# One graph-attention layer with linear-attention mixing and a routed feed-forward block

A Trainium2 kernel in raw Bass, and a series of changes to it. Each change is traced through the code, then its result is given.

The kernel runs seven phases, each a block of engine programs ordered by explicit semaphores, over 6250 nodes in 49 blocks and 100000 edges cut into 832 steps of 128. The aggregate phase takes 52 turns of 16 steps: GpSimd gathers value rows into `VG` by the indices in `m.IDX`, and ScalarE puts the edge weights into `EX` and into the last columns of `WV`. VectorE multiplies six of a turn's eight row pairs into `WV` and ScalarE multiplies pairs 3 and 7. TensorE then multiplies one-hot tiles by `WV` into four PSUM banks, and VectorE adds each bank into `ACC`. In the same turns the mixing branch is projected and normalised block by block, with `z_` semaphores between SyncE, ScalarE, TensorE and VectorE.

## The inputs

The reference program's inputs, by name, type and shape:

~~~text
x: float32 [6250, 256]
src: int32 [100000]
dst: int32 [100000]
L0_gnn_Wq: float32 [256, 256]
L0_gnn_Wk: float32 [256, 256]
L0_gnn_Wv: float32 [256, 256]
L0_gnn_Wo: float32 [256, 256]
L0_gnn_gamma: float32 [256]
L0_gnn_beta: float32 [256]
L0_mix_Wqkv: float32 [256, 768]
L0_mix_Wout: float32 [256, 256]
L0_mix_gamma: float32 [256]
L0_ffn_attention_mask: float32 [8, 1, 1, 512]
L0_ffn_wr: float32 [256, 1]
L0_ffn_br: float32 [1]
L0_ffn_w1: float32 [256, 1024]
L0_ffn_b1: float32 [1024]
L0_ffn_w2: float32 [1024, 256]
L0_ffn_b2: float32 [256]
~~~

## The kernel

This version passes the check below. Parts that the changes do not touch are left out, as marked.

~~~python
from contextlib import ExitStack
import numpy as np
import concourse.bass as bass
from concourse import mybir
F32 = mybir.dt.float32
I32 = mybir.dt.int32
ALU = mybir.AluOpType
ACT = mybir.ActivationFunctionType
AX = mybir.AxisListType.X
P = 128
N, D = 6250, 256
E = 100000
HEADS, DH = 8, 32
FF = 4 * D
NB = -(-N // P)
NLAST = N - (NB - 1) * P
TILES = -(-E // P)
ELAST = E - (TILES - 1) * P
GROUP = 16
STEPS = -(-(TILES + NB - 1) // GROUP) * GROUP
TURNS = STEPS // GROUP
SROWS = -(-STEPS // P)
CHUNKS = P // HEADS
CLEN = STEPS * P // CHUNKS
SCALE = float(DH) ** -0.5
KEEP = max(1, N // 2) - 1
EPS = 1e-5
BIG = 1e30
VW = D + 2
AW = D + HEADS
# ... lines 31 to 36 left out
    def inc(self, ins):
        ins.then_inc(self.sem, 1)
        self.n += 1
    def wait(self):
        self.eng.wait_ge(self.sem, self.now())
    def link(self, ins):
        self.inc(ins)
        self.wait()
# ... lines 45 to 51 left out
def ds(start, size):
    return bass.ds(start, size)
def blocks_of(nc, m, engine, i, h):
    return nc.values_load_multi_w_load_instructions(
        m.BT[0:1, ds(i * GROUP + 8 * h, 8)], engines=bass.OrderedEngineSet([engine]), min_val=0, max_val=NB - 1,
        skip_runtime_bounds_check_because="a block is a sum of NB - 1 comparisons")[1]
def half_rows(d, i, h):
    return d[:, :].rearrange("h (s e) -> s h e", e=P)[ds((i * 2 + h) * (GROUP // 2), GROUP // 2), :, :]
def setup_phase(nc, m, a):
    X = m.R1[:, 0:NB * D].rearrange("p (b c) -> p b c", b=NB)
# ... lines 62 to 66 left out
    ENDI, ENDF = take(SROWS, I32), take(SROWS)
    BELOW = take(SROWS * NB).rearrange("p (r b) -> p r b", r=SROWS)
    CUT, BLK, START = take(NB), take(NB), take(NB)
    SID, BF, TF, OFF = (take(SROWS) for _ in range(4))
    TI, BI = take(SROWS, I32), take(SROWS, I32)
    PADI = take(P, I32)
    PASSED = take(SROWS * NB).rearrange("p (r b) -> p r b", r=SROWS)
    DROW, SROW, KEY, MASK, MASK2 = (take(SROWS * P).rearrange("p (r e) -> p r e", r=SROWS) for _ in range(5))
    DINT, SINT = (take(SROWS * P, I32).rearrange("p (r e) -> p r e", r=SROWS) for _ in range(2))
    last1 = lambda v: v.rearrange("p (r o) -> p r o", o=1)
    FULL = TILES - 1
    PARTS = 7
    each = NB // PARTS
    with ExitStack() as ctx:
        sem = lambda n: m.sem(n)
        PT = ctx.enter_context(nc.psum_tensor("PT", [P, 4, 512], F32))
        PC = ctx.enter_context(nc.psum_tensor("PC", [P, 512], F32))
# ... lines 84 to 92 left out
        def _(sp):
            sp.wait_ge(end_set, 1)
            ends = a.dst[0:FULL * P].rearrange("(t e) -> t e", e=P)[:, P - 1:P]
            whole = FULL // P
            for r in range(whole + 1):
                n = min(P, FULL - r * P)
                sp.dma_start(ENDI[0:n, r:r + 1], ends[r * P:r * P + n, :],
                             allow_slow_non_contiguous=True).then_inc(end_in, 16)
            for k in range(PARTS - 1):
                sp.dma_start(X[:, k * each:(k + 1) * each, :],
                             a.x[k * each * P:(k + 1) * each * P, :].rearrange("(b p) c -> p b c", p=P)).then_inc(x_in[k], 16)
            k = PARTS - 1
            sp.dma_start(X[:, k * each:NB - 1, :],
                         a.x[k * each * P:(NB - 1) * P, :].rearrange("(b p) c -> p b c", p=P)).then_inc(x_in[k], 16)
            sp.wait_ge(x_zeroed, 1)
            sp.dma_start(X[0:NLAST, NB - 1, :], a.x[(NB - 1) * P:N, :]).then_inc(x_in[k], 16)
            sp.wait_ge(table_known, 1)
            for r in range(SROWS):
                n = min(P, STEPS - r * P)
                sp.dma_start(m.step_block[r * P:r * P + n].rearrange("(p o) -> p o", o=1),
                             BI[0:n, r:r + 1]).then_inc(table_out, 16)
                sp.dma_start(m.rel_rows[r * P:r * P + n, :], DROW[0:n, r, :]).then_inc(table_out, 16)
                sp.dma_start(m.key_rows[r * P:r * P + n, :], KEY[0:n, r, :]).then_inc(table_out, 16)
            sp.wait_ge(table_out, 48 * SROWS)
            sp.dma_start(m.BT[:, :], m.step_block[:].rearrange("(o s) -> o s", o=1)).then_inc(table_out, 16)
            sp.wait_ge(table_out, 48 * SROWS + 16)
# ... lines 119 to 181 left out
        def _(pe):
            pe.wait_ge(counted, 1)
            pe.wait_ge(made, 10)
            nc.tensor.matmul(PC[:, 0:NB], m.ones[:, :], CUT, start=True, stop=True).then_inc(counted, 1)
            pe.wait_ge(table_known, 1)
            for q, rows in enumerate((DROW, SROW)):
                for r in range(SROWS):
                    n = min(P, STEPS - r * P)
                    nc.tensor.transpose(PT[:, 2 * q + r // 4, (r % 4) * P:(r % 4) * P + n], rows[0:n, r, :],
                                        m.ident[0:n, 0:n]).then_inc(turned, 1)
# ... lines 192 to 236 left out
def projection_phase(nc, m, a):
    X = m.R1[:, 0:NB * D]
    QB = m.R2[:, 0:NB * D]
    XN = m.slots[:, 0:2 * D].rearrange("p (u c) -> p u c", u=2)
    XT = m.slots[:, 512:512 + 2 * D].rearrange("p (u k t) -> p u k t", u=2, k=2)
    KS = m.slots[:, 1024:1024 + 2 * D].rearrange("p (u c) -> p u c", u=2)
    MK = m.slots[:, 1536:1536 + 2 * D].rearrange("p (u c) -> p u c", u=2)
    TOP = m.slots[:, 2048:2048 + D]
    TOPT = m.slots[:, 2304:2306]
    DIAG = m.slots[:, 2560:2560 + D].rearrange("p (k c) -> p k c", k=2)
    last = NB // 2
    with ExitStack() as ctx:
        sem = lambda n: [m.sem(f"{n}{u}") for u in range(2)]
        PX = ctx.enter_context(nc.psum_tensor("PX", [P, 2, 512], F32))
        PP = ctx.enter_context(nc.psum_tensor("PP", [P, 2, 2, 512], F32))
# ... lines 252 to 259 left out
        def _(sp):
            def store(i, u):
                sp.wait_ge(xn_made[u], i + 1)
                sp.dma_start(m.xn_d[rows(i, u), :], XN[:, u, :]).then_inc(x_stored[u], 16)
                sp.wait_ge(xt_made[u], i + 1)
                sp.dma_start(m.xt_d[rows(i, u), :], turned_rows(XT[:, u, :, :])).then_inc(x_stored[u], 16)
            def free(i, u):
                sp.wait_ge(x_stored[u], (i + 1) * 32)
                sp.sem_inc(x_free[u], 1)
            for u in range(2):
                sp.sem_inc(x_free[u], 1)
            store(0, 0)
            store(0, 1)
            free(0, 0)
            with sp.Fori(1, last) as i:
                store(i, 0)
                free(i - 1, 1)
                store(i, 1)
                free(i, 0)
            store(last, 0)
            sp.wait_ge(x_stored[0], (last + 1) * 32)
            sp.wait_ge(x_stored[1], last * 32)
# ... lines 282 to 320 left out
            def turn(i, u):
                pe.wait_ge(xn_made[u], i + 1)
                for k in range(2):
                    ins = nc.tensor.transpose(PX[:, u, k * P:(k + 1) * P], XN[:, u, k * P:(k + 1) * P], m.ident[:, :])
                ins.then_inc(turned[u], 1)
# ... lines 326 to 354 left out
        def _(dve):
            t = Tally(dve, chain)
            def normalise(i, u, first=False):
# ... lines 358 to 361 left out
                nc.vector.tensor_scalar(XN[:, u, :], X[:, ds(b * D, D)], m.stat[:, ds(b, 1), 0], m.rstd[:, ds(b, 1)],
                                        ALU.subtract, ALU.mult).then_inc(xn_made[u], 1)
            def maximum(i, u, n=P):
                dve.wait_ge(copied[u], i * 3 + 3)
                t.wait()
                t.inc(nc.vector.tensor_tensor(TOP[0:n, :], TOP[0:n, :], MK[0:n, u, :], ALU.max))
                t.wait()
                dve.sem_inc(maxed[u], 1)
            t.link(nc.vector.memset(TOP, -BIG))
# ... lines 371 to 388 left out
def score_phase(nc, m, a):
    QB = m.R2[:, 0:NB * D]
    KG = m.slots.rearrange("p (j c) -> p j c", j=GROUP)
# ... lines 392 to 395 left out
    OH = take(16 * P).rearrange("p (h j e) -> p h j e", h=2, j=8)
    PR = take(1024).rearrange("p (g c) -> p g c", g=2)
    SC = take(P).rearrange("p (h n) -> p h n", h=2)
    ST = take(2 * P)[0:P // 2].rearrange("p (h e) -> p h e", h=2)
    XT = take(D).rearrange("p (k t) -> p k t", k=2)
    MK = take(D)
    VQ = take(2 * D)
    MV = take(2 * P + 2).rearrange("p (k w) -> p k w", k=2)
    KX = take(D)
    QM = take(D)
    QR = take(2 * HEADS).rearrange("p (s h) -> p s h", s=2)
    SUM = take(2 * P + 2).rearrange("p (k w) -> p k w", k=2)
    SAME, RDEN = take(P), take(2)
    CTX, CTXT = (take(2 * P).rearrange("p (k c) -> p k c", k=2) for _ in range(2))
    MIX = NB
    with ExitStack() as ctx:
        sem = lambda n: m.sem(n)
        PQ = ctx.enter_context(nc.psum_tensor("PQ", [P, 4, 512], F32))
        PT = ctx.enter_context(nc.psum_tensor("PTS", [P, 512], F32))
        PM = ctx.enter_context(nc.psum_tensor("PMX", [P, 2, 512], F32))
        PC = ctx.enter_context(nc.psum_tensor("PCX", [P, 512], F32))
# ... lines 417 to 435 left out
        def _(sp):
            def load(i, h):
                sp.dma_start(OH[:, h, :, :], m.rel_rows[ds((i * 2 + h) * 8, 8), :].rearrange("(o s) e -> o s e", o=1)
                             .broadcast_to([P, 8, P])).then_inc(rel_in[h], 16)
            def load_block(i):
                sp.dma_start(XT.rearrange("p k t -> p (k t)"), m.xt_d[rows(i), :]).then_inc(xt_in, 16)
                sp.dma_start(MK, m.mk_d[rows(i), :]).then_inc(mk_in, 16)
            def turn(i, store, then):
                sp.wait_ge(q_out[3], i * 2 + 1)
                load(i + 1, 0)
                if store:
                    sp.wait_ge(vq_made, i + 1)
                    sp.dma_start(m.v_d[rows(i), :], VQ[:, 0:D]).then_inc(v_stored, 16)
                if then:
                    sp.wait_ge(projected, i + 1)
                    sp.wait_ge(k_sub, i + 1)
                    load_block(i + 1)
                sp.wait_ge(q_out[3], i * 2 + 2)
                load(i + 1, 1)
                if store:
                    sp.wait_ge(q_made, i + 1)
                    sp.dma_start(m.qs_d[rows(i), :], QM).then_inc(qs_stored, 16)
            load(0, 0)
            load(0, 1)
# ... lines 460 to 467 left out
        @block.gpsimd
        def _(pool):
            nc.gpsimd.memset(SAME, 0.0).then_inc(same, 1)
            for g in range(P // DH):
                pool.wait_ge(same, g + 1)
                nc.gpsimd.memset(SAME[g * DH:(g + 1) * DH, g * DH:(g + 1) * DH], 1.0).then_inc(same, 1)
            def gather(i, first):
                for h in range(2):
                    pool.wait_ge(idx_made[h], i + 1)
                    for j in range(8 * h, 8 * h + 8):
                        if j % 2 == 0 and not first:
                            pool.wait_ge(mulled, i * 8 + j // 2 - 7)
                        if j % 2 == 0:
                            pool.sem_inc(passed, 1)
                        nc.gpsimd.indirect_dma_start(
                            out=KG[:, j, :], out_offset=None, in_=m.k_d[:, :],
                            in_offset=bass.IndirectOffsetOnAxis(ap=m.IDX[:, j:j + 1], axis=0)).then_inc(k_in[j], 16)
            gather(0, True)
            with pool.Fori(1, TURNS) as i:
                gather(i, False)
        @block.scalar
        def _(act):
            def store(i, h, first):
                act.wait_ge(turned[h], i + 1)
                if not first:
                    act.wait_ge(stored[h], i * 16)
                nc.scalar.activation(ST[:, h, :], PT[0:P // 2, h * P:(h + 1) * P], ACT.Copy).then_inc(copied[h], 1)
                act.wait_ge(copied[h], i + 1)
                act.dma_start(half_rows(m.score_d, i, h), ST[:, h, :]).then_inc(stored[h], 16)
            def mix(i, n, first):
                act.wait_ge(k_sub, i + 1)
                nc.scalar.activation(KX[0:n, :], KX[0:n, :], ACT.Exp).then_inc(k_exp, 1)
                act.wait_ge(projected, i + 1)
                if not first:
                    act.wait_ge(v_stored, i * 16)
                    act.wait_ge(q_sub, i + 0)
                nc.scalar.activation(VQ, PM[:, 0, :], ACT.Copy).then_inc(vq_made, 1)
                if not first:
                    act.wait_ge(ctx_out, i + 0)
                nc.scalar.activation(MV[:, :, 0:P], PM[:, 1, 0:D].rearrange("p (k c) -> p k c", k=2), ACT.Copy).then_inc(mv_made, 1)
                act.wait_ge(q_sub, i + 1)
                nc.scalar.activation(QM, QM, ACT.Exp).then_inc(q_exp, 1)
# ... lines 510 to 523 left out
            for h in range(2):
                act.wait_ge(stored[h], 16 * TURNS)
        @block.tensor
        def _(pe):
            def turn(i, h, first):
                pe.wait_ge(scored, i * 8 + 4 * h + 4)
                if h == 1:
                    pe.wait_ge(copied[0], i + 1)
                elif not first:
                    pe.wait_ge(copied[1], i + 0)
                pe.sem_inc(passed, 1)
                nc.tensor.transpose(PT[0:P // 2, h * P:(h + 1) * P], SC[:, h, :], m.ident[:, :]).then_inc(turned[h], 1)
# ... lines 536 to 554 left out
            def expand(i, first, n):
                for j in range(GROUP):
# ... lines 557 to 562 left out
                    if j % 2 == 0 and (g >= 4 or not first):
                        pe.wait_ge(mulled, i * 8 + g - 3)
                    ins = nc.tensor.matmul(PQ[:, g % 4, (j % 2) * D:(j % 2 + 1) * D], OH[:, j // 8, j % 8, :],
                                           QB[:, ds(block_of[j % 8] * D, D)], start=True, stop=True)
# ... lines 567 to 590 left out
        def _(dve):
# ... lines 592 to 594 left out
            def hots(i, h):
                dve.wait_ge(rel_in[h], (i + 1) * 16)
                nc.vector.tensor_scalar(OH[:, h, :, :], OH[:, h, :, :], m.iota_col[:, 0:1], None, ALU.is_equal).then_inc(hot[h], 1)
            def index(i, h):
                nc.vector.tensor_copy(m.IDX[:, 8 * h:8 * h + 8], m.SRC[:, ds(i * GROUP + 8 * h, 8)]).then_inc(idx_made[h], 1)
            def multiply(i, g, first):
                dve.wait_ge(q_out[g % 4], i * 2 + g // 4 + 1)
                dve.wait_ge(k_in[2 * g], (i + 1) * 16)
                dve.wait_ge(k_in[2 * g + 1], (i + 1) * 16)
                if g >= 2 or not first:
                    dve.wait_ge(scored, i * 8 + g - 1)
                nc.vector.tensor_tensor(PR[:, g % 2, :], PQ[:, g % 4, :], KG[:, 2 * g:2 * g + 2, :].rearrange("p j c -> p (j c)"),
                                        ALU.mult).then_inc(mulled, 1)
            def add_up(i, g, first):
                dve.wait_ge(mulled, i * 8 + g + 1)
                if g % 4 == 0 and not first:
                    dve.wait_ge(turned[g // 4], i + 0)
                nc.vector.tensor_reduce(SC[:, g // 4, (g % 4) * 2 * HEADS:(g % 4 + 1) * 2 * HEADS],
                                        PR[:, g % 2, :].rearrange("p (n d) -> p n d", d=DH), AX, ALU.add).then_inc(scored, 1)
            def mix(i, g, first):
                if g == 0:
                    dve.wait_ge(mk_in, i * 16 + 16)
                    if not first:
                        dve.wait_ge(ctx_out, i + 0)
                    nc.vector.tensor_tensor(KX, MK, m.TOPB[:, :], ALU.subtract).then_inc(k_sub, 1)
                if g == 3:
                    dve.wait_ge(vq_made, i + 1)
                    t.link(nc.vector.tensor_reduce(QR[:, 0, :], head(VQ[:, D:2 * D]), AX, ALU.max))
                    if not first:
                        dve.wait_ge(qs_stored, i * 16)
                    nc.vector.tensor_tensor(head(QM), head(VQ[:, D:2 * D]), over(QR[:, 0, :]), ALU.subtract).then_inc(q_sub, 1)
                if g == 5:
                    dve.wait_ge(q_exp, i + 1)
# ... lines 628 to 636 left out
            def turn(i, first, last, block):
                for g in range(8):
                    multiply(i, g, first)
                    if g == 1:
                        hots(i, 1)
                    if g:
                        add_up(i, g - 1, first)
                    if g == 4 and not last:
                        index(i + 1, 0)
                    if g == 5 and not last:
                        hots(i + 1, 0)
                    if block:
                        mix(i, g, first)
                add_up(i, 7, first)
                if not last:
                    index(i + 1, 1)
# ... lines 653 to 665 left out
            for k in range(2):
                t.inc(nc.vector.reciprocal(RDEN[:, k:k + 1], SUM[:, k, P:P + 1]))
            t.wait()
            dve.wait_ge(same, P // DH + 1)
            for k in range(2):
                nc.vector.scalar_tensor_tensor(out=CTX[:, k, :], in0=SUM[:, k, 0:P], scalar=RDEN[:, k:k + 1], in1=SAME,
# ... lines 672 to 676 left out
def softmax_phase(nc, m, a):
    S, KEY = m.R1[:, 0:CLEN], m.R1[:, CLEN:2 * CLEN]
    CUT, M = m.R2[:, 0:CLEN + 1], m.R2[:, CLEN + 1:2 * CLEN + 1]
    END = m.slots[:, 1024:1028]
    ENDS = m.slots[:, 1088:1088 + 4 * CHUNKS]
    MSK = m.slots[:, 1280:1280 + 2 * CHUNKS]
    TOP = m.slots[:, 1344:1346]
    with ExitStack() as ctx:
# ... lines 685 to 689 left out
        def _(sp):
            for h in range(HEADS):
                sp.dma_start(KEY[h * CHUNKS:(h + 1) * CHUNKS, :],
                             m.key_rows[:, :].rearrange("s e -> (s e)").rearrange("(c l) -> c l", c=CHUNKS)).then_inc(key_in, 16)
            sp.dma_start(S, m.score_d[:, :].rearrange("h (c l) -> (h c) l", c=CHUNKS)).then_inc(s_in, 16)
            sp.wait_ge(end_made, 2)
            sp.dma_start(m.end_d[:, :], END).then_inc(end_out, 16)
            sp.wait_ge(end_out, 16)
            for h in range(HEADS):
                sp.dma_start(ENDS[h * CHUNKS:(h + 1) * CHUNKS, :],
                             m.end_d[h * CHUNKS:(h + 1) * CHUNKS, :].rearrange("c k -> (c k)").rearrange("(o n) -> o n", o=1)
                             .broadcast_to([CHUNKS, 4 * CHUNKS])).then_inc(ends_in, 16)
            sp.wait_ge(exped, 1)
            sp.dma_start(m.ex_d[:, :].rearrange("h (c l) -> (h c) l", c=CHUNKS), S).then_inc(ex_out, 16)
            sp.wait_ge(ex_out, 16)
        @block.scalar
        def _(act):
            act.wait_ge(diff, 1)
            nc.scalar.activation(S, S, ACT.Exp, scale=SCALE).then_inc(exped, 1)
        @block.vector
        def _(dve):
            t = Tally(dve, chain)
            dve.wait_ge(key_in, 16 * HEADS)
            t.inc(nc.vector.memset(CUT[:, 0:1], -BIG))
            t.inc(nc.vector.memset(CUT[:, CLEN:CLEN + 1], -BIG))
            t.link(nc.vector.tensor_tensor(CUT[:, 1:CLEN], KEY[:, 1:CLEN], KEY[:, 0:CLEN - 1], ALU.not_equal))
            t.link(nc.vector.tensor_scalar(CUT[:, 1:CLEN], CUT[:, 1:CLEN], -BIG, None, ALU.mult))
            dve.wait_ge(s_in, 16)
            t.link(nc.vector.tensor_tensor_scan(M, CUT[:, 0:CLEN], S, -BIG, ALU.add, ALU.max))
            t.link(nc.vector.tensor_tensor_scan(M[:, ::-1], CUT[:, 1:CLEN + 1][:, ::-1], M[:, ::-1], -BIG, ALU.add, ALU.max))
            nc.vector.tensor_copy(END[:, 0:2], M[:, 0:CLEN:CLEN - 1]).then_inc(end_made, 1)
            nc.vector.tensor_copy(END[:, 2:4], KEY[:, 0:CLEN:CLEN - 1]).then_inc(end_made, 1)
            dve.wait_ge(ends_in, 16 * HEADS)
            ends = ENDS.rearrange("p (c v k) -> p c v k", v=2, k=2)
            msk = MSK.rearrange("p (c k) -> p c k", k=2)
            for e in range(2):
                t.link(nc.vector.tensor_scalar(msk, ends[:, :, 1, :], END[:, 2 + e:3 + e], -BIG, ALU.not_equal, ALU.mult))
                t.link(nc.vector.tensor_tensor(msk, msk, ends[:, :, 0, :], ALU.add))
                t.link(nc.vector.tensor_reduce(TOP[:, e:e + 1], MSK, AX, ALU.max))
            for e in range(2):
                t.link(nc.vector.tensor_scalar(CUT[:, 0:CLEN], KEY, END[:, 2 + e:3 + e], -BIG, ALU.not_equal, ALU.mult))
                t.link(nc.vector.scalar_tensor_tensor(out=M, in0=CUT[:, 0:CLEN], scalar=TOP[:, e:e + 1], in1=M,
                                                      op0=ALU.add, op1=ALU.max))
            nc.vector.tensor_tensor(S, S, M, ALU.subtract).then_inc(diff, 1)
def aggregate_phase(nc, m, a):
    ACC = m.R1
    VG = m.slots.rearrange("p (j c) -> p j c", j=GROUP)
    OH = m.R2[:, 0:16 * P].rearrange("p (h j e) -> p h j e", h=2, j=8)
    WV = m.R2[:, 2048:2048 + GROUP * AW].rearrange("p (j c) -> p j c", j=GROUP)
    XT = m.R2[0:P // 2, 6400:6400 + 2 * P].rearrange("p (h e) -> p h e", h=2)
    EX = m.R2[:, 6656:6656 + P].rearrange("p (h n) -> p h n", h=2)
# ... lines 741 to 744 left out
    QI, XI, Z, H, XB = (take(D) for _ in range(5))
    QT = take(D).rearrange("p (k t) -> p k t", k=2)
    BST, ST, SD = take(8)[:, 0:6], take(2), take(2)[:, 0:1]
    assert NB + 2 < TURNS
    with ExitStack() as ctx:
        sem = lambda n: m.sem(n)
        PA = ctx.enter_context(nc.psum_tensor("PACC", [P, 4, 512], F32))
        PT = ctx.enter_context(nc.psum_tensor("PTG", [P, 2, 512], F32))
# ... lines 753 to 758 left out
        w_made = [sem(f"g_w{h}") for h in range(2)]
        PZT = ctx.enter_context(nc.psum_tensor("PZT", [P, 512], F32))
        PZM = ctx.enter_context(nc.psum_tensor("PZM", [P, 512], F32))
        q_in, zx_in, z_turned, z_copied, z_mixed, z_taken = (sem(n) for n in (
            "z_qin", "z_xin", "z_turned", "z_copied", "z_mixed", "z_taken"))
        z_var, z_std, z_made, z_out, chain = (sem(n) for n in ("z_var", "z_std", "z_made", "z_out", "z_chain"))
        mulled_act = sem("g_mulled_act")
        block = ctx.enter_context(nc.Block())
        def wait_mulled(eng, i, pair):
            if pair % 4 == 3:
                eng.wait_ge(mulled_act, i * 2 + (pair // 4 + 1))
            else:
                eng.wait_ge(mulled, i * 12 + 2 * ((pair // 4) * 3 + pair % 4 + 1))
        @block.gpsimd
        def _(pool):
            def gather(i, first):
                for h in range(2):
                    pool.wait_ge(idx_made[h], i + 1)
                    for j in range(8 * h, 8 * h + 8):
                        if j % 2 == 0 and not first:
                            wait_mulled(pool, i - 1, j // 2)
                        if j % 2 == 0:
                            pool.sem_inc(passed, 1)
                        nc.gpsimd.indirect_dma_start(
                            out=VG[:, j, :], out_offset=None, in_=m.v_d[:, :],
                            in_offset=bass.IndirectOffsetOnAxis(ap=m.IDX[:, j:j + 1], axis=0)).then_inc(v_in[j], 16)
            gather(0, True)
            with pool.Fori(1, TURNS) as i:
                gather(i, False)
        @block.sync
        def _(sp):
# ... lines 790 to 802 left out
            load_q(0)
            sp.dma_start(XI, a.x[0:P, :]).then_inc(zx_in, 16)
            loads(0)
            sp.wait_ge(z_turned, 1)
            load_q(1)
            with sp.Fori(1, NB - 1) as i:
# ... lines 809 to 811 left out
                store_z(i - 1)
                sp.dma_start(XI, a.x[ds(i * P, P), :]).then_inc(zx_in, 16)
            loads(NB - 1)
            store_z(NB - 2)
            sp.dma_start(XI[0:NLAST, :], a.x[(NB - 1) * P:N, :]).then_inc(zx_in, 16)
            loads(NB)
            store_z(NB - 1)
            with sp.Fori(NB + 1, TURNS - 1) as i:
                loads(i)
            sp.wait_ge(z_out, 16 * NB)
        @block.scalar
        def _(act):
            def weights(i, h, first):
                act.wait_ge(turned[h], i + 1)
                if not first:
                    wait_mulled(act, i - 1, 4 * h + 2)
                    act.wait_ge(summed, i * GROUP + 8 * h - 8)
                nc.scalar.activation(EX[:, h, :], PT[:, h, 0:P // 2], ACT.Copy).then_inc(w_made[h], 1)
                nc.scalar.activation(WV[:, 8 * h:8 * h + 8, D:AW], PT[:, h, 0:P // 2].rearrange("p (j h) -> p j h", j=8),
                                     ACT.Copy).then_inc(w_made[h], 1)
            def multiply(i, h):
                pair = 4 * h + 3
                for j in (2 * pair, 2 * pair + 1):
                    act.wait_ge(v_in[j], (i + 1) * 16)
                act.wait_ge(w_made[h], i * 2 + 2)
                for j in (2 * pair, 2 * pair + 1):
                    for head in range(HEADS):
                        ins = nc.scalar.activation(WV[:, j, head * DH:(head + 1) * DH], VG[:, j, head * DH:(head + 1) * DH], ACT.Copy,
                                                   scale=EX[:, h, (j % 8) * HEADS + head:(j % 8) * HEADS + head + 1])
                ins.then_inc(mulled_act, 1)
            def root(b):
                act.wait_ge(z_var, b + 1)
                nc.scalar.activation(SD, ST[:, 1:2], ACT.Sqrt, bias=m.eps[:, :]).then_inc(z_std, 1)
            def copy_q(b):
                act.wait_ge(z_turned, b + 1)
                nc.scalar.activation(QT, PZT[:, 0:D].rearrange("p (k t) -> p k t", k=2), ACT.Copy).then_inc(z_copied, 1)
            weights(0, 0, True)
            weights(0, 1, True)
            copy_q(0)
            for h in range(2):
                multiply(0, h)
                weights(1, h, False)
            with act.Fori(1, NB) as i:
                root(i - 1)
                copy_q(i)
                for h in range(2):
                    multiply(i, h)
                    weights(i + 1, h, False)
            root(NB - 1)
            with act.Fori(NB, TURNS - 1) as i:
                for h in range(2):
                    multiply(i, h)
                    weights(i + 1, h, False)
            multiply(TURNS - 1, 0)
            multiply(TURNS - 1, 1)
        @block.tensor
        def _(pe):
            def turn(i, h, first):
                pe.wait_ge(x_in[h], (i + 1) * 16)
                if not first:
                    pe.wait_ge(w_made[h], i * 2)
                pe.sem_inc(passed, 1)
                nc.tensor.transpose(PT[:, h, 0:P // 2], XT[:, h, :], m.ident[0:P // 2, 0:P // 2]).then_inc(turned[h], 1)
# ... lines 875 to 881 left out
            def mix(b, first):
                pe.wait_ge(z_copied, b + 1)
                if not first:
                    pe.wait_ge(z_taken, b + 0)
                for k in range(2):
                    ins = nc.tensor.matmul(PZM[:, 0:D], QT[:, k, :], m.Wmix[:, k, :], start=(k == 0), stop=(k == 1))
                ins.then_inc(z_mixed, 1)
            def sums(i, first, last, z):
                for j in range(GROUP):
# ... lines 891 to 893 left out
                        mix(i, first)
                    if j % 8 == 0:
                        pe.wait_ge(hot, i * 2 + j // 8 + 1)
                        pe.wait_ge(w_made[j // 8], i * 2 + 2)
                    if j == 8 and not last:
                        turn(i + 1, 0, False)
                    if j % 2 == 0:
                        wait_mulled(pe, i, j // 2)
                    if j >= 4 or not first:
                        pe.wait_ge(added, i * GROUP + j - 3)
                    nc.tensor.matmul(PA[:, j % 4, 0:AW], OH[:, j // 8, j % 8, :], WV[:, j, :],
                                     start=True, stop=True).then_inc(summed, 1)
                if not last:
                    turn(i + 1, 1, False)
# ... lines 908 to 916 left out
        def _(dve):
            t = Tally(dve, chain)
            def z_stats(b):
                dve.wait_ge(z_mixed, b + 1)
                t.link(nc.vector.bn_stats(BST, PZM[:, 0:D]))
                dve.sem_inc(passed_v, 1)
                nc.vector.bn_aggr(ST, BST).then_inc(z_var, 1)
            def z_start(b):
                dve.wait_ge(z_std, b + 1)
                dve.wait_ge(z_var, b + 1)
                t.inc(nc.vector.reciprocal(SD, SD))
            def z_terms(b, k):
                if k == 0:
                    nc.vector.scalar_tensor_tensor(out=H, in0=PZM[:, 0:D], scalar=ST[:, 0:1], in1=m.rows[:, 2, :],
                                                   op0=ALU.subtract, op1=ALU.mult).then_inc(z_taken, 1)
                else:
                    dve.wait_ge(zx_in, (b + 1) * 16)
                    t.inc(nc.vector.tensor_tensor(XB, XI, m.rows[:, 1, :], ALU.add))
            def z_finish(b, first):
                t.wait()
                dve.wait_ge(z_taken, b + 1)
                if not first:
                    dve.wait_ge(z_out, b * 16)
                nc.vector.scalar_tensor_tensor(out=Z, in0=H, scalar=SD, in1=XB,
                                               op0=ALU.mult, op1=ALU.add).then_inc(z_made, 1)
            def index(i, h, first=False):
                if not first:
                    for j in (8 * h + 6, 8 * h + 7):
                        dve.wait_ge(v_in[j], i * 16)
                nc.vector.tensor_copy(m.IDX[:, 8 * h:8 * h + 8], m.SRC[:, ds(i * GROUP + 8 * h, 8)]).then_inc(idx_made[h], 1)
            def hots(i, h):
                nc.vector.tensor_tensor(OH[:, h, :, :], m.iota_row[:, :].rearrange("p (o n) -> p o n", o=1).broadcast_to([P, 8, P]),
                                        m.REL[:, ds(i * GROUP + 8 * h, 8)].rearrange("p (j o) -> p j o", o=1).broadcast_to([P, 8, P]),
                                        ALU.is_equal).then_inc(hot, 1)
            def multiply(i, j):
                dve.wait_ge(v_in[j], (i + 1) * 16)
                if j % 8 == 0:
                    dve.wait_ge(w_made[j // 8], i * 2 + 2)
                nc.vector.tensor_tensor(
                    WV[:, j, 0:D].rearrange("p (h d) -> p h d", d=DH), VG[:, j, :].rearrange("p (h d) -> p h d", d=DH),
                    EX[:, j // 8, (j % 8) * HEADS:(j % 8 + 1) * HEADS].rearrange("p (h o) -> p h o", o=1)
                    .broadcast_to([P, HEADS, DH]), ALU.mult).then_inc(mulled, 1)
            def add(i, j, b, first):
                dve.wait_ge(summed, i * GROUP + j + 1)
                if j or not first:
                    dve.wait_ge(added, i * GROUP + j)
                nc.vector.tensor_tensor(ACC[:, ds(b * AW, AW)], ACC[:, ds(b * AW, AW)], PA[:, j % 4, 0:AW],
                                        ALU.add).then_inc(added, 1)
            def turn(i, first, last, z):
                for g in range(8):
                    if g == 0:
                        hots(i, 1)
                    if g % 4 == 1:
                        block_of = blocks_of(nc, m, mybir.EngineType.DVE, i, g // 4)
                    if z and g == 3:
                        z_start(i - 1)
                    for k in range(2):
                        if g % 4 < 3:
                            multiply(i, 2 * g + k)
                        if g:
                            j = 2 * g - 2 + k
                            add(i, j, block_of[j % 8], first)
                        if z and g == 3:
                            z_terms(i - 1, k)
                    if z and g == 1:
                        z_stats(i - 1)
                    if z and g == 4:
                        z_finish(i - 1, z == 1)
                    if g == 4 and not last:
                        index(i + 1, 0)
                        hots(i + 1, 0)
                if not last:
                    index(i + 1, 1)
                add(i, GROUP - 2, block_of[6], False)
                add(i, GROUP - 1, block_of[7], False)
            nc.vector.memset(ACC[:, 0:NB * AW], 0.0).then_inc(zeroed, 1)
            dve.wait_ge(zeroed, 1)
            index(0, 0, True)
            index(0, 1, True)
            hots(0, 0)
            turn(0, True, False, 0)
            turn(1, False, False, 1)
            with dve.Fori(2, NB + 1) as i:
                t.enter(i - 2, 3)
                turn(i, False, False, 2)
# ... lines 1002 to 1005 left out
def output_phase(nc, m, a):
    ACC = m.R1
    XT = m.R2[:, 0:2 * NB * P].rearrange("p (k t) -> p k t", k=2)
    SL = m.slots
    XI = SL[:, 0:2 * D].rearrange("p (u c) -> p u c", u=2)
    NI = SL[:, 512:512 + 2 * D].rearrange("p (u c) -> p u c", u=2)
    AI = SL[:, 1024:1024 + 4 * D].rearrange("p (u c) -> p u c", u=2)
    AT = SL[:, 2048:2048 + 4 * D].rearrange("p (u k t) -> p u k t", u=2, k=4)
    Y = m.EX[:, 0:2 * D].rearrange("p (u c) -> p u c", u=2)
    G = m.EX[:, 512:512 + 2 * D].rearrange("p (u c) -> p u c", u=2)
    H = m.EX[:, 1024:1024 + 2 * D].rearrange("p (u c) -> p u c", u=2)
    X1 = m.EX[:, 1536:1536 + 2 * D].rearrange("p (u c) -> p u c", u=2)
    X2 = m.EX[:, 2048:2048 + 2 * D].rearrange("p (u c) -> p u c", u=2)
    JUNK = m.EX[:, 2560:2560 + D]
    DEN = m.EX[:, 2816:2816 + 2 * HEADS].rearrange("p (u h) -> p u h", u=2)
    BST = m.EX[:, 2880:2880 + 36].rearrange("p (u k c) -> p u k c", u=2, k=3)
    ST = m.EX[:, 2944:2944 + 12].rearrange("p (u k c) -> p u k c", u=2, k=3)
    SD = m.EX[:, 2976:2976 + 8].rearrange("p (u k) -> p u k", u=2)
    with ExitStack() as ctx:
        sem = lambda n: [m.sem(f"{n}{u}") for u in range(2)]
        PT = ctx.enter_context(nc.psum_tensor("POT", [P, 2, 512], F32))
        PO = ctx.enter_context(nc.psum_tensor("POO", [P, 2, 512], F32))
        PX = ctx.enter_context(nc.psum_tensor("POX", [P, 2, 512], F32))
# ... lines 1029 to 1037 left out
        def _(sp):
            def load(i, u, n):
                sp.dma_start(NI[:, u, :], m.xn_d[rows(i, u), :]).then_inc(n_in[u], 16)
                sp.dma_start(AI[:, u, D:2 * D], m.qs_d[rows(i, u), :]).then_inc(q_in[u], 16)
                sp.dma_start(XI[0:n, u, :], a.x[ds((i * 2 + u) * P, n), :]).then_inc(x_in[u], 16)
            load(0, 0, P)
            load(0, 1, P)
            with sp.Fori(0, last - 1) as i:
                for u in range(2):
                    sp.wait_ge(x2_made[u], i + 1)
                    load(i + 1, u, P)
            sp.wait_ge(x2_made[0], last)
            load(last, 0, NLAST)
        @block.scalar
        def _(act):
            def copy_a(i, u):
                act.wait_ge(turned[u], i + 1)
                nc.scalar.activation(AT[:, u, :, :], PT[:, u, :].rearrange("p (k t) -> p k t", k=4), ACT.Copy).then_inc(at_copied[u], 1)
            def root(i, u):
                act.wait_ge(var1[u], i + 1)
                nc.scalar.activation(SD[:, u, 0:2], ST[:, u, 0:2, 1], ACT.Sqrt, bias=m.eps[:, :]).then_inc(std1[u], 1)
            def root2(i, u):
                act.wait_ge(var2[u], i + 1)
                nc.scalar.activation(SD[:, u, 2:3], ST[:, u, 2, 1:2], ACT.Sqrt, bias=m.eps[:, :]).then_inc(std2[u], 1)
            def copy_x(i, u):
                act.wait_ge(x2_turned[u], i + 1)
                nc.scalar.activation(XT[:, :, ds((i * 2 + u) * P, P)], PX[:, u, 0:D].rearrange("p (k t) -> p k t", k=2),
                                     ACT.Copy).then_inc(x2_copied[u], 1)
            copy_a(0, 0)
            with act.Fori(0, last) as i:
                root(i, 0)
                copy_a(i, 1)
                root2(i, 0)
                copy_x(i, 0)
                root(i, 1)
                copy_a(i + 1, 0)
                root2(i, 1)
                copy_x(i, 1)
            root(last, 0)
            root2(last, 0)
            copy_x(last, 0)
# ... lines 1079 to 1111 left out
        def _(dve):
# ... lines 1113 to 1123 left out
            def norms(i, u):
# ... lines 1125 to 1132 left out
                t.inc(nc.vector.bn_aggr(ST[:, u, 0, :], BST[:, u, 0, :]))
                nc.vector.bn_aggr(ST[:, u, 1, :], BST[:, u, 1, :]).then_inc(var1[u], 1)
                t.wait()
                dve.wait_ge(var1[u], i + 1)
                t.inc(nc.vector.scalar_tensor_tensor(out=G[:, u, :], in0=Y[:, u, :], scalar=ST[:, u, 0, 0:1], in1=m.rows[:, 0, :],
# ... lines 1138 to 1147 left out
                dve.sem_inc(passed, 1)
                nc.vector.bn_aggr(ST[:, u, 2, :], BST[:, u, 2, :]).then_inc(var2[u], 1)
            def router(i, u):
                b = i * 2 + u
# ... lines 1152 to 1156 left out
                nc.vector.tensor_scalar(X2[:, u, :], X1[:, u, :], ST[:, u, 2, 0:1], SD[:, u, 2:3],
                                        ALU.subtract, ALU.mult).then_inc(x2_made[u], 1)
                dve.wait_ge(x2_made[u], i + 1)
                t.inc(nc.vector.tensor_tensor(ACC[:, ds(b * AW, D)], X1[:, u, :], X2[:, u, :], ALU.add))
# ... lines 1161 to 1183 left out
def feed_forward_phase(nc, m, a):
    BASE = m.R1
    XT = m.R2[:, 0:2 * NB * P].rearrange("p (k t) -> p k t", k=2)
    W1 = m.slots[:, 0:2 * FF].rearrange("p (k n) -> p k n", k=2)
    W2 = m.slots[:, 2 * FF:4 * FF].rearrange("p (c n) -> p c n", c=8)
    HT = m.EX[:, 0:8 * 512].rearrange("p (c t) -> p c t", c=8)
    TMP = m.EX[:, 4096:4096 + 4 * D].rearrange("p (u c) -> p u c", u=4)
    S = [m.EX[:, 5120 + 64 * k:5120 + 64 * k + NB] for k in range(10)]
    HI, LO, NEG, SGN, KEY, T1, T2, SEL, TIE, COEF = S
    C = m.EX[:, 5824:5856]
    U32 = mybir.dt.uint32
    groups = NB // 4
    with ExitStack() as ctx:
        sem = lambda n: m.sem(n)
        PH = ctx.enter_context(nc.psum_tensor("PFH", [P, 3, 512], F32))
        PY = ctx.enter_context(nc.psum_tensor("PFY", [P, 4, 512], F32))
        PS = ctx.enter_context(nc.psum_tensor("PFS", [P, 512], F32))
# ... lines 1201 to 1204 left out
        def _(sp):
            sp.dma_start(W1, a.L0_ffn_w1.rearrange("(k p) n -> p k n", p=P)).then_inc(w_in, 16)
            sp.dma_start(W2, a.L0_ffn_w2.rearrange("(c p) n -> p c n", p=P)).then_inc(w_in, 16)
            with sp.Fori(0, NB - 1) as b:
                sp.wait_ge(y_out, b + 1)
                sp.dma_start(a.out[ds(b * P, P), :], BASE[:, ds(b * AW, D)]).then_inc(stored, 16)
            sp.wait_ge(y_out, NB)
            sp.dma_start(a.out[(NB - 1) * P:N, :], BASE[0:NLAST, (NB - 1) * AW:(NB - 1) * AW + D]).then_inc(stored, 16)
            sp.wait_ge(stored, 16 * NB)
        @block.scalar
        def _(act):
            def group(i):
                for c in range(8):
                    act.wait_ge(h_made, i * 8 + c + 1)
                    nc.scalar.activation(HT[:, c, :], PH[:, c % 3, :], ACT.Gelu_apprx_tanh, bias=m.b1c[:, c:c + 1]).then_inc(h_act, 1)
            with act.Fori(0, groups) as i:
                group(i)
            for c in range(8):
                act.wait_ge(h_made, groups * 8 + c + 1)
                nc.scalar.activation(HT[:, c, 0:P], PH[:, c % 3, 0:P], ACT.Gelu_apprx_tanh, bias=m.b1c[:, c:c + 1]).then_inc(h_act, 1)
# ... lines 1225 to 1256 left out
        def _(dve):
# ... lines 1258 to 1309 left out
            def finish(i, b):
                k = i * 4 + b
                dve.wait_ge(y_made, k + 1)
                if not isinstance(i, int):
                    dve.wait_ge(y_out, k - 3)
                nc.vector.tensor_tensor(TMP[:, b, :], PY[:, b, 0:D], m.rows[:, 3, :], ALU.add).then_inc(tmp_made, 1)
                dve.wait_ge(tmp_made, k + 1)
                nc.vector.scalar_tensor_tensor(out=BASE[:, ds(k * AW, D)], in0=TMP[:, b, :], scalar=COEF[:, ds(k, 1)],
# ... lines 1318 to 1326 left out
def build_program(nc, a):
    m = Mem()
    with ExitStack() as ctx:
        sb = lambda n, shape, dt=F32: ctx.enter_context(nc.sbuf_tensor(n, shape, dt))
# ... lines 1331 to 1347 left out
        dram = lambda n, shape, dt=F32: nc.dram_tensor(n, shape, dt, kind="Internal").ap()
# ... lines 1349 to 1355 left out
        for phase in (setup_phase, projection_phase, score_phase, softmax_phase,
                      aggregate_phase, output_phase, feed_forward_phase)[:PHASES]:
            used = []
            m.sem = lambda name: used.append(nc.alloc_semaphore(name)) or used[-1]
# ... lines 1360 to 1362 left out
PHASES = 99
_INS = ["x", "src", "dst", "L0_gnn_Wq", "L0_gnn_Wk", "L0_gnn_Wv", "L0_gnn_Wo", "L0_gnn_gamma", "L0_gnn_beta",
        "L0_mix_Wqkv", "L0_mix_Wout", "L0_mix_gamma", "L0_ffn_attention_mask", "L0_ffn_wr", "L0_ffn_br",
        "L0_ffn_w1", "L0_ffn_b1", "L0_ffn_w2", "L0_ffn_b2"]
def kernel(**inputs):
# ... lines 1368 to 1371 left out
    for name in _INS:
        v = np.ascontiguousarray(inputs[name])
        arrays[f"in_{name}"] = v
        a.__dict__[name] = nc.dram_tensor(f"in_{name}", v.shape, mybir.dt.from_np(v.dtype), kind="ExternalInput").ap()
    a.out = nc.dram_tensor("out", (N, D), F32, kind="ExternalOutput").ap()
# ... lines 1377 to 1380 left out
~~~

## The check

Each version is built for the chip and then run in the instruction-level simulator with its race detector on. The run must end, and the outputs must be finite and agree with the reference within bounds. A version can fail by a data race (a PSUM bank conflict among them), a semaphore race, a deadlock, NaN or inf, wrong values, a read of memory that it has not written, or a refusal by the build. The simulator fills memory that was never written with NaN and refuses most reads of bytes that still belong to an earlier tile.

## Change 1, to the kernel above

~~~diff
--- before.py
+++ after.py
@@ -764,11 +764,11 @@
         z_var, z_std, z_made, z_out, chain = (sem(n) for n in ("z_var", "z_std", "z_made", "z_out", "z_chain"))
         mulled_act = sem("g_mulled_act")
         block = ctx.enter_context(nc.Block())
-        def wait_mulled(eng, i, pair):
-            if pair % 4 == 3:
-                eng.wait_ge(mulled_act, i * 2 + (pair // 4 + 1))
+        def wait_mulled(eng, i, j):
+            if j % 8 == 7:
+                eng.wait_ge(mulled_act, i * 2 + (j // 8 + 1))
             else:
-                eng.wait_ge(mulled, i * 12 + 2 * ((pair // 4) * 3 + pair % 4 + 1))
+                eng.wait_ge(mulled, i * 14 + (j // 8 * 7 + j % 8 + 1))
         @block.gpsimd
         def _(pool):
             def gather(i, first):
@@ -776,7 +776,8 @@
                     pool.wait_ge(idx_made[h], i + 1)
                     for j in range(8 * h, 8 * h + 8):
                         if j % 2 == 0 and not first:
-                            wait_mulled(pool, i - 1, j // 2)
+                            wait_mulled(pool, i - 1, j)
+                            wait_mulled(pool, i - 1, j + 1)
                         if j % 2 == 0:
                             pool.sem_inc(passed, 1)
                         nc.gpsimd.indirect_dma_start(
@@ -824,20 +825,19 @@
             def weights(i, h, first):
                 act.wait_ge(turned[h], i + 1)
                 if not first:
-                    wait_mulled(act, i - 1, 4 * h + 2)
+                    wait_mulled(act, i - 1, 8 * h + 6)
                     act.wait_ge(summed, i * GROUP + 8 * h - 8)
                 nc.scalar.activation(EX[:, h, :], PT[:, h, 0:P // 2], ACT.Copy).then_inc(w_made[h], 1)
                 nc.scalar.activation(WV[:, 8 * h:8 * h + 8, D:AW], PT[:, h, 0:P // 2].rearrange("p (j h) -> p j h", j=8),
                                      ACT.Copy).then_inc(w_made[h], 1)
             def multiply(i, h):
-                pair = 4 * h + 3
-                for j in (2 * pair, 2 * pair + 1):
-                    act.wait_ge(v_in[j], (i + 1) * 16)
+                j = 8 * h + 7
+                act.wait_ge(v_in[j], (i + 1) * 16)
                 act.wait_ge(w_made[h], i * 2 + 2)
-                for j in (2 * pair, 2 * pair + 1):
-                    for head in range(HEADS):
-                        ins = nc.scalar.activation(WV[:, j, head * DH:(head + 1) * DH], VG[:, j, head * DH:(head + 1) * DH], ACT.Copy,
-                                                   scale=EX[:, h, (j % 8) * HEADS + head:(j % 8) * HEADS + head + 1])
+                for head in range(HEADS):
+                    part = slice(head * DH, (head + 1) * DH)
+                    ins = nc.scalar.activation(WV[:, j, part], VG[:, j, part], ACT.Copy,
+                                               scale=EX[:, h, 7 * HEADS + head:7 * HEADS + head + 1])
                 ins.then_inc(mulled_act, 1)
             def root(b):
                 act.wait_ge(z_var, b + 1)
@@ -897,8 +897,7 @@
                         pe.wait_ge(w_made[j // 8], i * 2 + 2)
                     if j == 8 and not last:
                         turn(i + 1, 0, False)
-                    if j % 2 == 0:
-                        wait_mulled(pe, i, j // 2)
+                    wait_mulled(pe, i, j)
                     if j >= 4 or not first:
                         pe.wait_ge(added, i * GROUP + j - 3)
                     nc.tensor.matmul(PA[:, j % 4, 0:AW], OH[:, j // 8, j % 8, :], WV[:, j, :],
@@ -941,8 +940,7 @@
                                                op0=ALU.mult, op1=ALU.add).then_inc(z_made, 1)
             def index(i, h, first=False):
                 if not first:
-                    for j in (8 * h + 6, 8 * h + 7):
-                        dve.wait_ge(v_in[j], i * 16)
+                    dve.wait_ge(v_in[8 * h + 7], i * 16)
                 nc.vector.tensor_copy(m.IDX[:, 8 * h:8 * h + 8], m.SRC[:, ds(i * GROUP + 8 * h, 8)]).then_inc(idx_made[h], 1)
             def hots(i, h):
                 nc.vector.tensor_tensor(OH[:, h, :, :], m.iota_row[:, :].rearrange("p (o n) -> p o n", o=1).broadcast_to([P, 8, P]),
@@ -970,8 +968,10 @@
                         block_of = blocks_of(nc, m, mybir.EngineType.DVE, i, g // 4)
                     if z and g == 3:
                         z_start(i - 1)
+                    if g == 4 and not last:
+                        index(i + 1, 0)
                     for k in range(2):
-                        if g % 4 < 3:
+                        if (2 * g + k) % 8 < 7:
                             multiply(i, 2 * g + k)
                         if g:
                             j = 2 * g - 2 + k
@@ -983,7 +983,6 @@
                     if z and g == 4:
                         z_finish(i - 1, z == 1)
                     if g == 4 and not last:
-                        index(i + 1, 0)
                         hots(i + 1, 0)
                 if not last:
                     index(i + 1, 1)
~~~

The change moves the last row but one of each half from ScalarE to VectorE, has `wait_mulled` name a row instead of a pair, and moves `index(i + 1, 0)` ahead of its step's multiplies. Two things are to be checked: whether `wait_mulled`'s fourteen counts a turn match the order of VectorE's multiplies, and whether every gather reading a half of `m.IDX` is known complete, with `index` waiting on `v_in[8 * h + 7]` alone, before that half is overwritten.

With `if (2 * g + k) % 8 < 7:` VectorE multiplies rows 0 to 6 and then 8 to 14, each adding one to `mulled`. Row 6 is a turn's seventh increment, row 8 the eighth and row 14 the fourteenth, which is `j // 8 * 7 + j % 8 + 1`. Rows 7 and 15 are ScalarE's and bring `mulled_act` to `i * 2 + 1` and `i * 2 + 2`. TensorE waits before every row, a gather waits for both rows of its pair, and `weights` waits for row `8 * h + 6`, VectorE's last reader of `EX[:, h, :]`. The counts match.

`index(i + 1, 0)` now opens step four. VectorE has by then issued multiplies 0 to 6, each behind `dve.wait_ge(v_in[j], (i + 1) * 16)`, and `index` waits for the same count on `v_in[7]`, so all eight gathers from that half are complete. `index(i + 1, 1)` follows multiplies 8 to 14 and waits on `v_in[15]`. The wait on `v_in[7]` can be met, because that gather needs only `index(i, 0)`, issued before turn i, and multiplies of turn i - 1.

Verdict: it passes the check.

Result: the version passed the check.

## Change 2, to the kernel above

This one passes the check and is taken as given; later changes start from it.

~~~diff
--- before.py
+++ after.py
@@ -768,7 +768,7 @@
             if pair % 4 == 3:
                 eng.wait_ge(mulled_act, i * 2 + (pair // 4 + 1))
             else:
-                eng.wait_ge(mulled, i * 12 + 2 * ((pair // 4) * 3 + pair % 4 + 1))
+                eng.wait_ge(mulled, i * 6 + ((pair // 4) * 3 + pair % 4 + 1))
         @block.gpsimd
         def _(pool):
             def gather(i, first):
@@ -921,19 +921,14 @@
                 t.link(nc.vector.bn_stats(BST, PZM[:, 0:D]))
                 dve.sem_inc(passed_v, 1)
                 nc.vector.bn_aggr(ST, BST).then_inc(z_var, 1)
-            def z_start(b):
+            def z_finish(b, first):
                 dve.wait_ge(z_std, b + 1)
                 dve.wait_ge(z_var, b + 1)
-                t.inc(nc.vector.reciprocal(SD, SD))
-            def z_terms(b, k):
-                if k == 0:
-                    nc.vector.scalar_tensor_tensor(out=H, in0=PZM[:, 0:D], scalar=ST[:, 0:1], in1=m.rows[:, 2, :],
-                                                   op0=ALU.subtract, op1=ALU.mult).then_inc(z_taken, 1)
-                else:
-                    dve.wait_ge(zx_in, (b + 1) * 16)
-                    t.inc(nc.vector.tensor_tensor(XB, XI, m.rows[:, 1, :], ALU.add))
-            def z_finish(b, first):
-                t.wait()
+                t.link(nc.vector.reciprocal(SD, SD))
+                nc.vector.scalar_tensor_tensor(out=H, in0=PZM[:, 0:D], scalar=ST[:, 0:1], in1=m.rows[:, 2, :],
+                                               op0=ALU.subtract, op1=ALU.mult).then_inc(z_taken, 1)
+                dve.wait_ge(zx_in, (b + 1) * 16)
+                t.link(nc.vector.tensor_tensor(XB, XI, m.rows[:, 1, :], ALU.add))
                 dve.wait_ge(z_taken, b + 1)
                 if not first:
                     dve.wait_ge(z_out, b * 16)
@@ -948,14 +943,16 @@
                 nc.vector.tensor_tensor(OH[:, h, :, :], m.iota_row[:, :].rearrange("p (o n) -> p o n", o=1).broadcast_to([P, 8, P]),
                                         m.REL[:, ds(i * GROUP + 8 * h, 8)].rearrange("p (j o) -> p j o", o=1).broadcast_to([P, 8, P]),
                                         ALU.is_equal).then_inc(hot, 1)
-            def multiply(i, j):
-                dve.wait_ge(v_in[j], (i + 1) * 16)
-                if j % 8 == 0:
-                    dve.wait_ge(w_made[j // 8], i * 2 + 2)
+            def multiply(i, g):
+                dve.wait_ge(v_in[2 * g], (i + 1) * 16)
+                dve.wait_ge(v_in[2 * g + 1], (i + 1) * 16)
+                if g % 4 == 0:
+                    dve.wait_ge(w_made[g // 4], i * 2 + 2)
                 nc.vector.tensor_tensor(
-                    WV[:, j, 0:D].rearrange("p (h d) -> p h d", d=DH), VG[:, j, :].rearrange("p (h d) -> p h d", d=DH),
-                    EX[:, j // 8, (j % 8) * HEADS:(j % 8 + 1) * HEADS].rearrange("p (h o) -> p h o", o=1)
-                    .broadcast_to([P, HEADS, DH]), ALU.mult).then_inc(mulled, 1)
+                    WV[:, 2 * g:2 * g + 2, 0:D].rearrange("p j (h d) -> p j h d", d=DH),
+                    VG[:, 2 * g:2 * g + 2, :].rearrange("p j (h d) -> p j h d", d=DH),
+                    EX[:, g // 4, (g % 4) * 2 * HEADS:(g % 4 + 1) * 2 * HEADS].rearrange("p (j h o) -> p j h o", j=2, o=1)
+                    .broadcast_to([P, 2, HEADS, DH]), ALU.mult).then_inc(mulled, 1)
             def add(i, j, b, first):
                 dve.wait_ge(summed, i * GROUP + j + 1)
                 if j or not first:
@@ -966,22 +963,17 @@
                 for g in range(8):
                     if g == 0:
                         hots(i, 1)
-                    if g % 4 == 1:
-                        block_of = blocks_of(nc, m, mybir.EngineType.DVE, i, g // 4)
-                    if z and g == 3:
-                        z_start(i - 1)
-                    for k in range(2):
-                        if g % 4 < 3:
-                            multiply(i, 2 * g + k)
-                        if g:
-                            j = 2 * g - 2 + k
-                            add(i, j, block_of[j % 8], first)
-                        if z and g == 3:
-                            z_terms(i - 1, k)
+                    if g % 4 < 3:
+                        multiply(i, g)
                     if z and g == 1:
                         z_stats(i - 1)
                     if z and g == 4:
                         z_finish(i - 1, z == 1)
+                    if g % 4 == 1:
+                        block_of = blocks_of(nc, m, mybir.EngineType.DVE, i, g // 4)
+                    if g:
+                        add(i, 2 * g - 2, block_of[(2 * g - 2) % 8], first)
+                        add(i, 2 * g - 1, block_of[(2 * g - 1) % 8], first)
                     if g == 4 and not last:
                         index(i + 1, 0)
                         hots(i + 1, 0)
~~~

## Change 3, on top of change 2

~~~diff
--- before.py
+++ after.py
@@ -824,7 +824,7 @@
             def weights(i, h, first):
                 act.wait_ge(turned[h], i + 1)
                 if not first:
-                    wait_mulled(act, i - 1, 4 * h + 2)
+                    act.wait_ge(mulled, i * 8 + 4 * h - 4)
                     act.wait_ge(summed, i * GROUP + 8 * h - 8)
                 nc.scalar.activation(EX[:, h, :], PT[:, h, 0:P // 2], ACT.Copy).then_inc(w_made[h], 1)
                 nc.scalar.activation(WV[:, 8 * h:8 * h + 8, D:AW], PT[:, h, 0:P // 2].rearrange("p (j h) -> p j h", j=8),
~~~

The change replaces the call to `wait_mulled` in ScalarE's `weights` with a direct wait for `mulled` to reach `i * 8 + 4 * h - 4`. Two things are to be checked: whether every VectorE multiply reading the old `EX[:, h]` is counted by that value, and whether VectorE can bring `mulled` to that value in every turn without the `w_made[h]` increments that this `weights` call has yet to make.

VectorE makes six `mulled` increments a turn, three per half. The multiplies that read the old `EX[:, h, :]` are counted once `mulled` reaches 6(i - 1) + 3h + 3. The new value `i * 8 + 4 * h - 4` exceeds that by 2i + h - 1, at least 1 for every i from 1, so no reader is missed.

The excess grows with the turn. `weights(1, 0)` asks for 4, `weights(1, 1)` for 8 and `weights(2, 0)` for 12, exactly the total after turn 1; all three can be met. `weights(2, 1)` asks for 16. In turn 2 pairs 0, 1 and 2 bring `mulled` to 13, 14 and 15, since `weights(2, 0)` has raised `w_made[0]` to 6.

The sixteenth increment is pair 4 of turn 2. `multiply(2, 4)` waits for `w_made[1]` to reach `i * 2 + 2`, which is 6, while turns 0 and 1 have left it at 4. Only `weights(2, 1)` adds the next two, and ScalarE is held there for the sixteenth. Each engine waits for the other.

Verdict: it deadlocks.

Result: the version deadlocked.

~~~text
DeadlockException: Deadlock detected!
simulate(): machine quiescent with 6 timeline(s) still parked — deadlock:
  Core 0: ACT waits for DVE, DVE waits for ACT.
  The program has branches, so an instruction said to be still to come may never run.
  Core 0: ACT is stuck at I-3040 (EventSemaphore, just before kernel.py:829): g_mulled (Sem107) is 15 and must be >= 16. DVE I-3968 (TensorTensor, kernel.py:951) adds 1 on each pass of its loop, and DVE is stuck in that loop at I-4076; 17 more instructions would add to it.
  Core 0: DVE is stuck at I-4076 (TensorTensor, kernel.py:951): g_w1 (Sem130) is 4 and must be >= 6. ACT I-3041 (Activation, kernel.py:829) would add 1, but comes 1 instruction after I-3040, where ACT is stuck; 3 more instructions would add to it.
[cut]
~~~

## Change 4, on top of change 2

~~~diff
--- before.py
+++ after.py
@@ -762,13 +762,7 @@
         q_in, zx_in, z_turned, z_copied, z_mixed, z_taken = (sem(n) for n in (
             "z_qin", "z_xin", "z_turned", "z_copied", "z_mixed", "z_taken"))
         z_var, z_std, z_made, z_out, chain = (sem(n) for n in ("z_var", "z_std", "z_made", "z_out", "z_chain"))
-        mulled_act = sem("g_mulled_act")
         block = ctx.enter_context(nc.Block())
-        def wait_mulled(eng, i, pair):
-            if pair % 4 == 3:
-                eng.wait_ge(mulled_act, i * 2 + (pair // 4 + 1))
-            else:
-                eng.wait_ge(mulled, i * 6 + ((pair // 4) * 3 + pair % 4 + 1))
         @block.gpsimd
         def _(pool):
             def gather(i, first):
@@ -776,7 +770,7 @@
                     pool.wait_ge(idx_made[h], i + 1)
                     for j in range(8 * h, 8 * h + 8):
                         if j % 2 == 0 and not first:
-                            wait_mulled(pool, i - 1, j // 2)
+                            pool.wait_ge(mulled, i * 8 + j // 2 - 7)
                         if j % 2 == 0:
                             pool.sem_inc(passed, 1)
                         nc.gpsimd.indirect_dma_start(
@@ -824,21 +818,11 @@
             def weights(i, h, first):
                 act.wait_ge(turned[h], i + 1)
                 if not first:
-                    wait_mulled(act, i - 1, 4 * h + 2)
+                    act.wait_ge(mulled, i * 8 + 4 * h - 4)
                     act.wait_ge(summed, i * GROUP + 8 * h - 8)
                 nc.scalar.activation(EX[:, h, :], PT[:, h, 0:P // 2], ACT.Copy).then_inc(w_made[h], 1)
                 nc.scalar.activation(WV[:, 8 * h:8 * h + 8, D:AW], PT[:, h, 0:P // 2].rearrange("p (j h) -> p j h", j=8),
                                      ACT.Copy).then_inc(w_made[h], 1)
-            def multiply(i, h):
-                pair = 4 * h + 3
-                for j in (2 * pair, 2 * pair + 1):
-                    act.wait_ge(v_in[j], (i + 1) * 16)
-                act.wait_ge(w_made[h], i * 2 + 2)
-                for j in (2 * pair, 2 * pair + 1):
-                    for head in range(HEADS):
-                        ins = nc.scalar.activation(WV[:, j, head * DH:(head + 1) * DH], VG[:, j, head * DH:(head + 1) * DH], ACT.Copy,
-                                                   scale=EX[:, h, (j % 8) * HEADS + head:(j % 8) * HEADS + head + 1])
-                ins.then_inc(mulled_act, 1)
             def root(b):
                 act.wait_ge(z_var, b + 1)
                 nc.scalar.activation(SD, ST[:, 1:2], ACT.Sqrt, bias=m.eps[:, :]).then_inc(z_std, 1)
@@ -848,22 +832,17 @@
             weights(0, 0, True)
             weights(0, 1, True)
             copy_q(0)
-            for h in range(2):
-                multiply(0, h)
-                weights(1, h, False)
+            weights(1, 0, False)
+            weights(1, 1, False)
             with act.Fori(1, NB) as i:
                 root(i - 1)
                 copy_q(i)
-                for h in range(2):
-                    multiply(i, h)
-                    weights(i + 1, h, False)
+                weights(i + 1, 0, False)
+                weights(i + 1, 1, False)
             root(NB - 1)
-            with act.Fori(NB, TURNS - 1) as i:
-                for h in range(2):
-                    multiply(i, h)
-                    weights(i + 1, h, False)
-            multiply(TURNS - 1, 0)
-            multiply(TURNS - 1, 1)
+            with act.Fori(NB + 1, TURNS) as i:
+                weights(i, 0, False)
+                weights(i, 1, False)
         @block.tensor
         def _(pe):
             def turn(i, h, first):
@@ -898,7 +877,7 @@
                     if j == 8 and not last:
                         turn(i + 1, 0, False)
                     if j % 2 == 0:
-                        wait_mulled(pe, i, j // 2)
+                        pe.wait_ge(mulled, i * 8 + j // 2 + 1)
                     if j >= 4 or not first:
                         pe.wait_ge(added, i * GROUP + j - 3)
                     nc.tensor.matmul(PA[:, j % 4, 0:AW], OH[:, j // 8, j % 8, :], WV[:, j, :],
@@ -934,10 +913,7 @@
                     dve.wait_ge(z_out, b * 16)
                 nc.vector.scalar_tensor_tensor(out=Z, in0=H, scalar=SD, in1=XB,
                                                op0=ALU.mult, op1=ALU.add).then_inc(z_made, 1)
-            def index(i, h, first=False):
-                if not first:
-                    for j in (8 * h + 6, 8 * h + 7):
-                        dve.wait_ge(v_in[j], i * 16)
+            def index(i, h):
                 nc.vector.tensor_copy(m.IDX[:, 8 * h:8 * h + 8], m.SRC[:, ds(i * GROUP + 8 * h, 8)]).then_inc(idx_made[h], 1)
             def hots(i, h):
                 nc.vector.tensor_tensor(OH[:, h, :, :], m.iota_row[:, :].rearrange("p (o n) -> p o n", o=1).broadcast_to([P, 8, P]),
@@ -963,8 +939,7 @@
                 for g in range(8):
                     if g == 0:
                         hots(i, 1)
-                    if g % 4 < 3:
-                        multiply(i, g)
+                    multiply(i, g)
                     if z and g == 1:
                         z_stats(i - 1)
                     if z and g == 4:
@@ -983,8 +958,8 @@
                 add(i, GROUP - 1, block_of[7], False)
             nc.vector.memset(ACC[:, 0:NB * AW], 0.0).then_inc(zeroed, 1)
             dve.wait_ge(zeroed, 1)
-            index(0, 0, True)
-            index(0, 1, True)
+            index(0, 0)
+            index(0, 1)
             hots(0, 0)
             turn(0, True, False, 0)
             turn(1, False, False, 1)
~~~

The change gives all sixteen rows' multiplies to VectorE, removes ScalarE's `multiply` and `mulled_act`, counts `mulled` eight a turn, and drops the `v_in` waits from `index`. Two things are to be checked: whether VectorE's own multiplies have waited for every gather reading a half of `m.IDX` before `index` overwrites it, and whether ScalarE's reshaped loops call `weights` once per turn and half with `mulled` values covering `EX`'s readers.

`multiply(i, g)` runs at all eight steps and waits for `v_in[2 * g]` and `v_in[2 * g + 1]` to reach `(i + 1) * 16`. `index(i + 1, 0)` stands in step four behind multiplies 0 to 4 on VectorE's in-order queue, so the gathers of rows 0 to 7 are complete when it writes that half. `index(i + 1, 1)` follows multiply 7 and so rows 8 to 15. The dropped waits are all made by the multiplies.

Pair g of turn i is `mulled` increment 8i + g + 1. TensorE's `i * 8 + j // 2 + 1` names it, and GpSimd's `i * 8 + j // 2 - 7` names the same pair one turn earlier. `weights(i, h)` asks for `i * 8 + 4 * h - 4`, pair 4h + 3 of turn i - 1, the last reader of `EX[:, h, :]`; of the `weights` calls, that multiply needs none later than `weights(i - 1, h)`.

ScalarE calls `weights` for turns 0 and 1 outside the loops, for 2 to 49 in `act.Fori(1, NB)`, and for 50 and 51 in `act.Fori(NB + 1, TURNS)`: all 52 turns, once per half.

Verdict: it passes the check.

Result: the version passed the check.
